# A change to a kernel

A Trainium2 kernel in raw Bass. Each change is traced through the code before it is run; then its result is given, and at the end why.

## The inputs

From the reference program:

~~~python
kernel_name = 'mk_gnn_preln_d2_gnn_r8_7b115a'
~~~

The reference program's inputs, by name, type and shape:

~~~text
x: float32 [12500, 128]
src: int32 [212500]
dst: int32 [212500]
edge_type_8: int32 [212500]
L0_gnn_W_rel: float32 [8, 128, 128]
L0_gnn_W_self: float32 [128, 128]
L0_gnn_b_conv: float32 [128]
L0_gnn_ln1_g: float32 [128]
L0_gnn_ln1_b: float32 [128]
L0_gnn_ln2_g: float32 [128]
L0_gnn_ln2_b: float32 [128]
L0_gnn_W1: float32 [128, 512]
L0_gnn_b1: float32 [512]
L0_gnn_W2: float32 [512, 128]
L0_gnn_b2: float32 [128]
L1_gnn_coeffs_t: float32 [3]
L1_gnn_lin_weight: float32 [3, 128, 128]
L1_gnn_lin_bias: float32 [3, 128]
L1_gnn_att_src: float32 [3, 1, 4, 32]
L1_gnn_att_dst: float32 [3, 1, 4, 32]
~~~

## The kernel

This version passes the check below. Parts that the changes do not touch are left out, as marked.

~~~python
import concourse.bass as bass
import numpy as np
from concourse import mybir
from contextlib import ExitStack
P = 128
N, E, D, R, H = 12500, 212500, 128, 8, 512
HEADS, HC = 4, 32
BLOCKS = -(-N // P)
TAIL_ROWS = N - (BLOCKS - 1) * P
CHUNKS = 16
GROUP = CHUNKS * P
GROUPS = -(-E // GROUP)
# ... lines 13 to 15 left out
WIDE = 14
# ... lines 17 to 22 left out
XT = D + HEADS
HD = HC + 1
RUNS = 4
MAIN = GROUPS - 1
SLOTS = 4
QUAD = 4
SHIFT = 2
AGAIN = 0
PARTS = 4
QUADS = -(-(BLOCKS + SHIFT) // QUAD)
LAG = 2
AHEAD = GROUPS // SLOTS - LAG
# ... lines 35 to 42 left out
assert AHEAD - 1 == (MAIN - 3) // SLOTS - LAG and (BLOCKS + SHIFT) % QUAD == 0 and BLOCKS % WIDE == 0 and FIRST_TURN + -(-CHUNKS // TURNS) <= WIDE and EARLY < WIDE - 4 and BLOCKS % BATCH == 0 and GROUPS % SLOTS == 0 and BLOCKS % 2 == 0 and (MAIN - 3) % SLOTS == 0
# ... lines 44 to 48 left out
def first_of(n):
    return max(n * QUAD - SHIFT, 0) if isinstance(n, int) else n * QUAD - SHIFT
# ... lines 51 to 54 left out
class Chain:
    def __init__(self, eng, sem, base=0):
        self.eng, self.sem, self.base, self.n = eng, sem, base, 0
    def step(self, ins):
        self.beside(ins)
        self.wait()
    def beside(self, ins):
        self.n += 1
        ins.then_inc(self.sem, 1)
    def wait(self):
        self.eng.wait_ge(self.sem, self.base + self.n)
class Attention:
    def __init__(self, sem, kind):
# ... lines 68 to 73 left out
        self.node_ps = sem(f"{kind}_node_ps")
# ... lines 75 to 80 left out
        self.tail_ready = sem(f"{kind}_tail_ready")
        self.pick_ready = sem(f"{kind}_pick_ready")
# ... lines 83 to 85 left out
        self.sem = sem
# ... lines 87 to 113 left out
def build(nc, x, src, dst, typ, W_rel, W_self, b_conv, g1, b1n, g2, b2n, W1, b1, W2, b2,
# ... lines 115 to 117 left out
    xt_table = dram("xt_table", (BLOCKS * P, XT))
    x_mid = dram("x_mid", (P, BLOCKS, D))
    ctx = ExitStack()
    with ctx:
        sb = lambda name, shape, dt=f32: ctx.enter_context(nc.sbuf_tensor(name, shape, dt))
        pb = lambda name, shape, dt=f32: ctx.enter_context(nc.psum_tensor(name, shape, dt))
        sem = lambda name: ctx.enter_context(nc.semaphore(name))
# ... lines 125 to 127 left out
        iota1 = sb("iota1", [P, P])
# ... lines 129 to 135 left out
        wx = sb("wx", [P, XT + HEADS])
        bx = sb("bx", [P, XT + HEADS])
# ... lines 138 to 170 left out
        A, Y, X = (sb(name, [P, QUAD, D]) for name in ("A", "Y", "X"))
# ... lines 172 to 176 left out
        G = sb("G", [P, SLOTS, CHUNKS, XT])
        onehot = sb("onehot", [P, CHUNKS, P])
        M = sb("M", [P, CHUNKS, HEADS, HD])
# ... lines 180 to 197 left out
        g_flat = G[:, :, :, :].rearrange("p s a b -> p (s a b)")
        o_flat = onehot[:, :, :].rearrange("p a b -> p (a b)")
        m_flat = M[:, :, :, :].rearrange("p c h k -> p (c h k)")
# ... lines 201 to 217 left out
        xt_sbuf = w_all[:, 0:QUAD * XT].rearrange("p (j k) -> p j k", k=XT)
        tT = Y[:, :, :].rearrange("p j d -> p (j d)")
# ... lines 220 to 223 left out
        S = agg_flat[:, 0:(BLOCKS + 1) * XT].rearrange("p (b k) -> p b k", k=XT)
# ... lines 225 to 237 left out
        ones = iota1[:, 0:1]
        quad = pb("quad", [P, 2048])
        banks = [quad[:, k * 512:k * 512 + 512] for k in range(4)] + [pb(f"bank{i}", [P, 512])[:, :] for i in range(4, 8)]
        pick_key = banks[5][:, RUNS * 2 * HEADS:RUNS * 2 * HEADS + 2 * CHUNKS].rearrange("p (k c) -> p k c", k=2)
# ... lines 242 to 244 left out
        picks = [onehot[:, :, :], m_flat[:, 0:CHUNKS * P].rearrange("p (a b) -> p a b", b=P)]
# ... lines 246 to 254 left out
            "h_norm", "h_ready", "hT_ps", "hT_sb", "xw_ps", "xwB_ps", "xwA_sb", "xwB_sb"))
        s_store = [sem(f"s_store{k}") for k in range(STORES)]
        tables_ready = [sem("tables_ready0"), sem("tables_ready1")]
        idx_ready = [sem("idx_ready0"), sem("idx_ready1")]
        gathered = [[sem(f"gathered{k}_{i}") for i in range(SLOTS)] for k in range(2)]
        last_gathered = [sem(f"last_gathered{k}") for k in range(PARTS)]
        oh_ready, agg_done, c_group = (sem(n) for n in ("oh_ready", "agg_done", "c_group"))
        again_free, again_idx, again_gathered = sem("again_free"), sem("again_idx"), sem("again_gathered")
        again_oh, again_done, c_again = sem("again_oh"), sem("again_done"), sem("c_again")
        c_dense = sem("c_dense")
        agg_set, self_rows, self_t, self_sb, self_ps, self_done = (sem(n) for n in (
            "agg_set", "self_rows", "self_t", "self_sb", "self_ps", "self_done"))
        s_xt, s_mid, s_back, mid_ready, dense_over = (sem(n) for n in ("s_xt", "s_mid", "s_back", "mid_ready", "dense_over"))
        (input_done, y_read, norm2_done, norm3_done, affine_done, gelu_done, t_ps, t_sb, up_ps, up_sb,
         down_ps, xt_ps, xt_sb) = (sem(n) for n in (
             "input_done", "y_read", "norm2_done", "norm3_done", "affine_done", "gelu_done", "t_ps", "t_sb",
             "up_ps", "up_sb", "down_ps", "xt_ps", "xt_sb"))
# ... lines 272 to 279 stand in the diff
        dve_stop, pe_stop, sp_stop, pool_stop, act_stop = (Stops(sem(f"{n}_stop")) for n in ("dve", "pe", "sp", "pool", "act"))
        def load_block(eng, g):
            return eng.value_load(plan[0:1, bass.ds(g, 1), 0:1], min_val=0, max_val=BLOCKS - 1)
        def load_count(eng):
            return eng.value_load(count[0:1, 0:1], min_val=1, max_val=GROUPS)
        def load_rest(eng, i):
            ways = eng.value_load(rest[0:1, 2, bass.ds(i, 1)], min_val=1, max_val=BLOCKS * RUNS)
            passes = eng.value_load(rest[0:1, 3, bass.ds(i, 1)], min_val=0, max_val=GROUPS * BLOCKS * RUNS)
            return ways, passes
        def rest_block(i):
            return rest[0:1, 1, bass.ds(i, 1)]
        def load_redo(eng, i):
            return eng.value_load(redo[0:1, bass.ds(i, 1)], min_val=0, max_val=BLOCKS - QUAD)
        def load_late(eng, i):
            return eng.value_load(redo[0:1, bass.ds(i, 1)], min_val=0, max_val=first_of(AHEAD) - QUAD)
        def load_redo_count(eng):
            return eng.value_load(redo_count[0:1, 0:1], min_val=1, max_val=QUADS)
        def load_rest_group(eng, i):
            return eng.value_load(rest[0:1, 0, bass.ds(i, 1)], min_val=0, max_val=GROUPS - 1)
        def load_rows(eng, lo, hi, done):
            eng.dma_start(x_res[:, lo:hi, :], x[lo * P:hi * P, :].rearrange("(b p) d -> p b d", p=P)).then_inc(done, 16)
# ... lines 301 to 305 left out
        def _(sp):
# ... lines 307 to 310 left out
            sp.dma_start(rows[:, 0, :], b_conv.rearrange("(o d) -> o d", o=1).to_broadcast([P, D])).then_inc(s_rows, 16)
# ... lines 312 to 332 left out
            def store_quad(n, lo):
                sp.wait_ge(mid_ready, n + 1)
                sp.dma_start(x_mid[:, bass.ds(lo, QUAD), :], X[:, :, :]).then_inc(s_mid, 16)
                sp.wait_ge(xt_sb, n + 1)
                sp.dma_start(xt_table.rearrange("(b p) k -> p b k", p=P)[:, bass.ds(lo, QUAD), :], xt_sbuf[:, :, :]).then_inc(s_xt, 16)
            store_quad(0, first_of(0))
            sp.wait_ge(s_mid, 16)
            sp.wait_ge(s_xt, 16)
            for n in range(1, AHEAD):
                store_quad(n, first_of(n))
            sp.wait_ge(s_mid, 16 * AHEAD)
            sp.wait_ge(s_xt, 16 * AHEAD)
            sp.wait_ge(s_plan, 2)
            n = load_redo_count(sp)
            with sp.Fori(0, n) as i:
                store_quad(i + AHEAD, load_redo(sp, i))
            sp.wait_ge(s_xt, n * 16 + 16 * AHEAD)
            sp.sem_inc(tables_ready[1], 1)
            sp.wait_ge(s_mid, n * 16 + 16 * AHEAD)
            sp.wait_ge(dense_over, 1)
            for lo in range(0, BLOCKS, 2 * WIDE):
                hi = min(lo + 2 * WIDE, BLOCKS)
                sp.dma_start(x_res[:, lo:hi, :], x_mid[:, lo:hi, :]).then_inc(s_back, 16)
# ... lines 356 to 372 stand in the diff
            g = nc.gpsimd
            g.memset(ident[:, :], 0.0).then_inc(s_ident, 1)
            pool.wait_ge(s_ident, 1)
            g.affine_select(out=ident[:, :], in_=ident[:, :], compare_op=ALU.not_equal, fill=1.0, base=0,
                            pattern=[[-1, P]], channel_multiplier=1).then_inc(s_ident, 1)
            pool.wait_ge(s_ident, 2)
            for tile, fill in ((src_raw, 0), (typ_raw, 0), (dst_raw, -1)):
                g.memset(tile[96:GROUPS, LAST:], fill).then_inc(s_edges_set, 1)
            pool.wait_ge(s_edges_set, 3)
            g.memset(x_res[:, BLOCKS - 1:, :], 0.0).then_inc(s_const, 1)
            g.memset(agg[:, BLOCKS:, :], 0.0).then_inc(s_const, 1)
            g.memset(rstd_all[:, BLOCKS:], 0.0).then_inc(s_const, 1)
            g.memset(shift_all[:, BLOCKS:], 0.0).then_inc(s_const, 1)
            g.memset(idx_all[:, GROUPS:, :], 0).then_inc(s_const, 1)
            pool.wait_ge(h_norm, 2)
            pool.wait_ge(s_edges, 16 * 9)
# ... lines 389 to 399 left out
            g.iota(iota1[:, :], pattern=[[1, P]], base=1, channel_multiplier=0,
# ... lines 401 to 411 left out
            def gather(table, s, width, done):
                for c in range(CHUNKS):
                    g.indirect_dma_start(out=G[:, s, c, 0:width], out_offset=None, in_=table,
                                         in_offset=bass.IndirectOffsetOnAxis(ap=idx[:, s, c:c + 1], axis=0)).then_inc(done, 16)
# ... lines 416 to 434 left out
            for gr in range(2 * SLOTS - 1, MAIN - 1):
                first_gather(gr)
            pool.wait_ge(idx_ready[0], MAIN)
            pool.wait_ge(agg_done, MAIN - SLOTS)
            pool_stop(pool)
            for c in range(CHUNKS):
                g.indirect_dma_start(out=G[:, seat(MAIN - 1), c, 0:D], out_offset=None, in_=rel_table,
                                     in_offset=bass.IndirectOffsetOnAxis(ap=idx[:, seat(MAIN - 1), c:c + 1], axis=0)).then_inc(last_gathered[c * PARTS // CHUNKS], 16)
# ... lines 443 to 445 left out
            with pool.Fori(0, n) as i:
# ... lines 447 to 449 left out
                gather(xt_table, MAIN % SLOTS, XT, rest_gathered)
            def att_gather(gr, s, first=False):
                pool.wait_ge(idx_ready[1], gr + 1)
                if not first:
                    pool.wait_ge(groups.msg_ready, (gr - SLOTS) * 3 + 3)
                    pool.wait_ge(groups.tail_ready, gr - SLOTS + 1)
                elif s == MAIN % SLOTS:
                    pool.wait_ge(rest_free, n + 1)
                pool_stop(pool)
                gather(xt_table, s, XT, gathered[1][s])
            for s in range(SLOTS):
                att_gather(s, s, True)
            for i in range(0, (MAIN - SLOTS) // SLOTS):
                for s in range(SLOTS):
                    att_gather(i * SLOTS + s + SLOTS, s)
            for gr in range((MAIN // SLOTS) * SLOTS, MAIN):
                att_gather(gr, gr % SLOTS)
        @block.scalar
        def _(act):
# ... lines 469 to 474 left out
            def load_ahead(i, j):
# ... lines 476 to 480 left out
                if j == WIDE - 1 and i + 3 == ROUNDS:
                    act.dma_start(x_res[0:TAIL_ROWS, BLOCKS - 1, :], x[(BLOCKS - 1) * P:N, :]).then_inc(s_x[ROUNDS - 1], 16)
            def load_weights(i, j):
# ... lines 484 to 490 left out
                for k, v in enumerate((g1, b1n, b2)):
                    if (i, j) == (2, 4 * k):
                        act.dma_start(rows[:, k + 1, :], v.rearrange("(o d) -> o d", o=1).to_broadcast([P, D])).then_inc(s_load, 16)
                if (i, j) == (3, 0):
                    act.dma_start(coef[:, :], coeffs.rearrange("(o d) -> o d", o=1).to_broadcast([P, 3])).then_inc(s_load, 16)
# ... lines 496 to 524 left out
            for i in range(ROUNDS):
                for j in range(WIDE):
# ... lines 527 to 533 left out
                    if j == BATCH:
                        a.activation(agg[:, i * WIDE:(i + 1) * WIDE, :], rows[:, 0:1, :].to_broadcast([P, WIDE, D]), ACT.Copy).then_inc(agg_set, 1)
# ... lines 536 to 538 left out
            def next_indices(k, gr, s, done):
                act.wait_ge(gathered[k][s], done)
# ... lines 541 to 566 left out
            def input_norm(n, lo):
                if not isinstance(n, int) or n:
                    act.wait_ge(xt_ps, n)
                act_stop(act)
                for j in range(QUAD):
                    a.activation(Y[:, j, :], row_of(x_res, lo, j), ACT.Relu,
                                 bias=shift_all[:, bass.ds(lo + j, 1)], scale=rstd_all[:, bass.ds(lo + j, 1)]).then_inc(input_done, 1)
            def first_gelu(n):
                act.wait_ge(affine_done, n + 1)
                a.activation(A[:, :, :], A[:, :, :], ACT.Gelu).then_inc(gelu_done, 1)
# ... lines 577 to 580 left out
            def forward(n):
                act.wait_ge(y_read, n + 1)
                turned(n, 0, ACT.Copy)
                if not isinstance(n, int) or n:
# ... lines 585 to 594 left out
            def quad_scalar(n, lo, last, own):
                if not last:
                    load_indices(n * SLOTS + (LAG + 1) * SLOTS)
                if own:
                    if not isinstance(n, int) or n:
                        act.wait_ge(s_xt, n * 16)
                    self_scalar(n, QUAD)
                    if last:
                        self_scalar(n + 1, BLOCKS - AHEAD * QUAD)
# ... lines 604 to 610 left out
                if not last and n < AHEAD - 2:
# ... lines 612 to 614 left out
            for n in range(1, AHEAD - 1):
                quad_scalar(n, first_of(n), False, True)
            quad_scalar(AHEAD - 1, first_of(AHEAD - 1), True, True)
            n = load_redo_count(act)
            with act.Fori(0, n) as i:
                quad_scalar(i + AHEAD, load_redo(act, i), True, False)
            act.wait_ge(last_gathered[PARTS - 1], 16 * CHUNKS // PARTS)
            act.wait_ge(idx_turned, 1)
            first_indices(1, range(MAIN % SLOTS))
            def att_scalar(kind, n, k, s):
# ... lines 625 to 630 left out
                if kind is groups and (not isinstance(n, int) or n):
# ... lines 632 to 634 left out
                a.activation(M[:, :, :, HC:HD].rearrange("p c h o -> p c (h o)"), z[:, :, :], ACT.Exp).then_inc(kind.wcol_ready, 1)
                act.wait_ge(kind.wcol_ready, n + 1)
                act_stop(act)
                for c in range(ACT_FROM, CHUNKS):
                    for hd in range(HEADS):
                        ins = a.activation(M[:, c, hd, 0:HC], G[:, s, c, hd * HC:(hd + 1) * HC], ACT.Copy, scale=M[:, c, hd, HC:HD])
                ins.then_inc(kind.tail_ready, 1)
            def listed_index(i, free):
# ... lines 643 to 645 left out
                a.copy(idx[:, MAIN % SLOTS, :], idx_all[:, bass.ds(group, 1), :].rearrange("p a c -> p (a c)")).then_inc(rest_idx, 1)
# ... lines 647 to 649 left out
            a.activation(S, ident4[:, :, :].rearrange("p (o h) e -> p o (h e)", o=1)[:, :, 0:XT].to_broadcast([P, BLOCKS + 1, XT]), ACT.Copy,
                         scale=0.0).then_inc(state_set, 1)
            with act.Fori(0, n) as i:
                ways, passes = load_rest(act, i)
                with act.Fori(0, ways) as u:
                    att_scalar(listed, passes + u, 1, MAIN % SLOTS)
# ... lines 656 to 658 left out
            first_indices(1, range(MAIN % SLOTS, SLOTS))
            att_scalar(groups, 0, 0, 0)
            next_indices(1, 0, 0, 16 * CHUNKS)
            for i in range(0, (MAIN - 3) // SLOTS):
                for s in range(SLOTS):
                    gr = i * SLOTS + s + 1
                    att_scalar(groups, gr, (s + 1) % 2, (s + 1) % SLOTS)
                    next_indices(1, gr, (s + 1) % SLOTS, i * (16 * CHUNKS) + 16 * CHUNKS * (1 + (s + 1) // SLOTS))
            for gr in (MAIN - 2, MAIN - 1):
                att_scalar(groups, gr, gr % 2, gr % SLOTS)
        @block.vector
        def _(dve):
# ... lines 671 to 684 left out
            def norm_columns(c, i, done, lo=0, hi=WIDE):
                c.beside(v.tensor_copy(rstd_all[:, bass.ds(i * WIDE + lo, hi - lo)], rs[:, lo:hi]))
                c.step(v.scalar_tensor_tensor(shift_all[:, bass.ds(i * WIDE + lo, hi - lo)], mv[:, lo:hi, 0], -1.0, rs[:, lo:hi], ALU.mult, ALU.mult))
                dve.sem_inc(done, 1)
# ... lines 689 to 702 left out
            dve_stop(dve)
# ... lines 704 to 710 left out
            dve_stop(dve)
# ... lines 712 to 721 left out
            def more_stats(i, j):
                base = i * WIDE_STEPS + FIRST_STEPS
                if j < 4:
                    lo, hi = (0, 4, 8, 12, WIDE)[j:j + 2]
                    if j == 0:
                        dve.wait_ge(s_x[i + 1], 16 * (WIDE // BATCH + (1 if i + 2 == ROUNDS else 0)))
                        dve_stop(dve)
                    for k in range(lo, hi - 1):
                        block_stats(i + 1, k)
                    ins = v.bn_stats(stats[:, hi - 1, :], x_res[:, bass.ds((i + 1) * WIDE + hi - 1, 1), :].rearrange("p a d -> p (a d)"))
                    if j == 3:
                        Chain(dve, c_dve, base).beside(ins)
                if j == 4:
                    dve.wait_ge(c_dve, base + 1)
                    dve_stop(dve)
                if j in (4, 5):
                    for k in range((j - 4) * (WIDE // 2), (j - 3) * (WIDE // 2)):
                        ins = v.bn_aggr(mv[:, k, :], stats[:, k, :])
                    Chain(dve, c_dve, base).beside(ins)
                if j == 6:
                    dve.wait_ge(c_dve, base + 3)
                    dve_stop(dve)
# ... lines 744 to 749 left out
            def turned(b, s, turns):
                dve.wait_ge(hT_ps, b + 1)
                dve_stop(dve)
                for n, k in enumerate(turns):
                    piece = banks[7 * s][:, P + n * GROUPS:P + (n + 1) * GROUPS]
                    ins = v.tensor_copy(idx_all[:, 0:GROUPS, :].rearrange("p g c -> p c g")[:, k, :], piece)
                    if k == CHUNKS - 1:
                        ins.then_inc(idx_set, 1)
# ... lines 758 to 784 left out
            for q in range(CHUNKS // 4):
                dve.wait_ge(dst_ps, q + 1)
                dve_stop(dve)
                ch.beside(v.tensor_copy(dst16[:, :, :].rearrange("p g c -> p c g")[:, 4 * q:4 * q + 4, :],
                                        banks[DST_BANKS[q]][:, 0:4 * GROUPS].rearrange("p (c g) -> p c g", c=4)))
            ch.beside(v.tensor_reduce(spanc[:, 1:2], dst_flat, AX.X, ALU.max))
            ch.beside(v.tensor_reduce(spanc[:, 0:1], dst_flat[:, 0:LAST], AX.X, ALU.min))
            ch.beside(v.tensor_reduce(spanc[:, 4:5], dst_flat[:, LAST:], AX.X, ALU.min))
            ch.step(v.tensor_scalar(spanc[:, 5:6], iotap[0:GROUPS, :], float(GROUPS - 1), float(1 << 20), ALU.is_equal, ALU.mult))
# ... lines 794 to 827 left out
            c.beside(v.tensor_scalar(spanc[:, 11:12], iotap[0:GROUPS, :], float(MAIN), None, ALU.is_equal))
# ... lines 829 to 840 left out
            base_ps = banks[1][:, 0:GROUPS].rearrange("p (g o) -> p g o", o=1).to_broadcast([P, GROUPS, CHUNKS])
# ... lines 842 to 845 left out
            c.beside(v.memset(nkey_all[:, MAIN:, :], 0.0))
            dve.wait_ge(s_setpe, 2)
            c.step(v.tensor_reduce(spanc[:, 4:5], banks[0][0:GROUPS, 0:P], AX.X, ALU.max))
# ... lines 849 to 854 left out
            c.step(v.tensor_scalar(quad_col[:, 1:2], iotap[0:QUADS, :], float(AHEAD), None, ALU.is_ge))
# ... lines 856 to 862 left out
            c.beside(v.tensor_scalar(compact4, iota[0:QUADS, 0:QUADS], quad_col[:, 1:2], quad_col[:, 0:1], ALU.is_equal, ALU.mult))
            c.step(v.tensor_scalar(compact, iota[0:GROUPS, 0:GROUPS], spanc[:, 8:9], spanc[:, 6:7], ALU.is_equal, ALU.mult))
# ... lines 865 to 878 left out
            def pick_nodes(key_ps, k, picked=oh_ready):
                v.tensor_tensor(picks[k], iota1[:, :].rearrange("p (o e) -> p o e", o=1).to_broadcast([P, CHUNKS, P]),
                                key_ps.rearrange("p (c o) -> p c o", o=1).to_broadcast([P, CHUNKS, P]), ALU.is_equal).then_inc(picked, 1)
# ... lines 882 to 884 left out
            def add_sums(c, n, g, first, k, summed=agg_done):
                dve.wait_ge(summed, n + 1)
                dve_stop(dve)
# ... lines 888 to 908 left out
            ch.beside(v.tensor_copy(wx[:, :], banks[4][:, 0:XT + HEADS]))
            ch.beside(v.tensor_copy(bx[:, :], banks[4][:, XT + HEADS:2 * (XT + HEADS)]))
            ch.beside(v.tensor_tensor(b1col[:, :], b1col[:, :], banks[4][:, 2 * (XT + HEADS):2 * (XT + HEADS) + H // P], ALU.add))
            ch.step(v.tensor_scalar(w1[:, :], w1[:, :], cols[:, 0:1], None, ALU.mult))
            dve.sem_inc(s_setdve, 1)
            def norm_stats(c, k, row):
                stats_steps(nc, c, dve_stop, [row(j) for j in range(QUAD)], stats, mv[:, 0:QUAD, :], var[:, 0:QUAD], tmp[:, 0:QUAD],
                            rstd3[k][:, :], shift3[k][:, :])
                dve_stop(dve)
            def norm_row(k, j, row):
                return v.tensor_scalar(A[:, j, :], row, rstd3[k][:, j:j + 1], shift3[k][:, j:j + 1], ALU.mult, ALU.add)
            rows_ps = lambda k: row_ps[:, k:k + 1, :].to_broadcast([P, QUAD, D])
            quad_chain = lambda n, done: Chain(dve, c_dense, n * DENSE + done)
# ... lines 922 to 928 left out
            def quad_affine(n):
                c = quad_chain(n, STATS_STEPS + QUAD)
                dve_stop(dve)
                c.step(v.tensor_tensor(A[:, :, :], A[:, :, :], rows_ps(0), ALU.mult))
                v.tensor_tensor(A[:, :, :], A[:, :, :], rows_ps(1), ALU.add).then_inc(affine_done, 1)
            def quad_second(n, lo):
                c = quad_chain(n, STATS_STEPS + QUAD + 1)
                if not isinstance(n, int) or n:
                    dve.wait_ge(s_mid, n * 16)
                dve_stop(dve)
                c.beside(v.tensor_tensor(X[:, :, :], x_res[:, bass.ds(lo, QUAD), :], rows_ps(2), ALU.add))
                dve.wait_ge(gelu_done, n + 1)
                dve.wait_ge(input_done, n * QUAD + QUAD)
                dve_stop(dve)
                c.step(v.tensor_tensor(Y[:, :, :], Y[:, :, :], A[:, :, :], ALU.add))
                norm_stats(c, 1, lambda j: Y[:, j, :])
                for j in range(QUAD):
                    norm_row(1, j, Y[:, j, :]).then_inc(norm2_done, 1)
                v.tensor_tensor(X[:, :, :], X[:, :, :], Y[:, :, :], ALU.add).then_inc(y_read, 1)
            def quad_third(n):
# ... lines 949 to 951 left out
                dve_stop(dve)
                c.step(v.tensor_tensor(X[:, :, :], X[:, :, :], banks[3][:, :].rearrange("p (j d) -> p j d", d=D), ALU.add))
                dve.sem_inc(mid_ready, 1)
                norm_stats(c, 2, lambda j: X[:, j, :])
                for j in range(QUAD):
                    norm_row(2, j, X[:, j, :]).then_inc(norm3_done, 1)
            def quad_out(n, lo):
                c = quad_chain(n, STATS_STEPS * 3 + QUAD + 4)
                dve.wait_ge(xt_ps, n + 1)
                dve_stop(dve)
                for h in range(2):
                    both = banks[4 - h][:, 0:2 * (XT + HEADS)].rearrange("p (j k) -> p j k", k=XT + HEADS)
                    bias = bx[:, :].rearrange("p (o k) -> p o k", o=1).to_broadcast([P, 2, XT + HEADS])
                    v.tensor_tensor(am[:, bass.ds(lo + 2 * h, 2), 0:HEADS], both[:, :, XT:], bias[:, :, XT:], ALU.add)
                    c.beside(v.tensor_tensor(xt_sbuf[:, 2 * h:2 * h + 2, :], both[:, :, 0:XT], bias[:, :, 0:XT], ALU.add))
# ... lines 967 to 969 left out
            def group_step(g, k, more):
                c = Chain(dve, c_group, g * 3 + (1 if isinstance(g, int) and g == MAIN - 1 else 2))
# ... lines 972 to 974 left out
            def self_add(m, count):
                dve.wait_ge(self_ps, m + 1)
                dve_stop(dve)
# ... lines 978 to 980 left out
            def add_listed():
                RPASS, RHEAD = 15, 2
                n = load_count(dve)
                with dve.Fori(0, n) as i:
# ... lines 985 to 988 left out
                    dve_stop(dve)
                    c.beside(v.memset(place[:, :], 0.0))
                    c.step(v.tensor_scalar(rel0[:, :], row_of(dst16, group), pick(base_all), -(P - 1) / 2, ALU.subtract, ALU.add))
                    dve_stop(dve)
                    with dve.Fori(0, ways) as u:
                        c = Chain(dve, c_again, (passes + u) * RPASS + i * RHEAD + RHEAD)
                        c.beside(v.scalar_tensor_tensor(rel[:, :], place[:, 0:1].to_broadcast([P, CHUNKS]), -float(P), rel0[:, :], ALU.mult, ALU.add))
                        c.beside(v.tensor_tensor(here[:, :], place[0:1, 0:1], rest_block(i), ALU.add))
                        c.beside(v.tensor_scalar(fresh[:, :], row_of(nkey_all, group), 0.0, None, ALU.is_equal))
                        c.step(v.tensor_scalar(low[:, :], row_of(dst16, group), P - 1, None, ALU.bitwise_and))
                        dve_stop(dve)
# ... lines 1000 to 1003 left out
                        c.step(v.scalar_tensor_tensor(rest_key, place[:, 1:2].to_broadcast([P, CHUNKS]), 0.0, nkey[:, :], ALU.is_equal, ALU.mult))
# ... lines 1005 to 1010 left out
                        c.step(v.scalar_tensor_tensor(place[:, 1:2], place[:, 2:3], 0.0, place[:, 1:2], ALU.is_equal, ALU.mult))
# ... lines 1012 to 1023 left out
            def turn_tables():
                dve.wait_ge(idx_ready[0], MAIN)
                v.scalar_tensor_tensor(nkey_all[:, :, :], run_all[:, :, :], float(RUNS), nkey_all[:, :, :], ALU.is_lt, ALU.mult).then_inc(c_prep, 1)
                v.tensor_scalar(idx_all[:, :, :], idx_all[:, :, :], 3, None, ALU.arith_shift_right).then_inc(idx_turned, 1)
            def quad_vector(n):
# ... lines 1029 to 1031 left out
                quad_first(n, first_of(n))
# ... lines 1033 to 1035 left out
                quad_second(n, first_of(n))
                group_step(g + 3, 1, True)
                quad_third(n)
                quad_out(n, first_of(n))
            def last_vector(n):
# ... lines 1041 to 1043 left out
                self_add(n + 1, BLOCKS - AHEAD * QUAD)
                quad_first(n, first_of(n))
                quad_affine(n)
                quad_second(n, first_of(n))
# ... lines 1048 to 1050 left out
                quad_out(n, first_of(n))
                group_step(g + 2, 0, False)
            quad_vector(0)
            for n in range(1, AHEAD - 1):
                quad_vector(n)
            last_vector(AHEAD - 1)
            n = load_redo_count(dve)
            with dve.Fori(0, n) as i:
                lo = load_redo(dve, i)
                m = i + AHEAD
# ... lines 1061 to 1069 left out
            def prepare(kind, c, nk, run, k):
                c0 = c.n
                c.beside(v.tensor_copy(pick_key[:, k, :], nk))
                c.step(v.tensor_tensor(in_run[:, k, :, :], run.rearrange("p (o c) -> p o c", o=1).to_broadcast([P, RUNS, CHUNKS]),
                                       iota[:, 0:RUNS].rearrange("p (j o) -> p j o", o=1).to_broadcast([P, RUNS, CHUNKS]), ALU.is_equal))
                c.beside(v.tensor_scalar(off_run[:, k, :, :], in_run[:, k, :, :], 1.0, BIG, ALU.subtract, ALU.mult))
                c.step(v.tensor_tensor(keyed, in_run[:, k, :, :], nk.rearrange("p (o c) -> p o c", o=1).to_broadcast([P, RUNS, CHUNKS]), ALU.mult))
                c.step(v.tensor_reduce(slot_key[:, :], keyed, AX.X, ALU.max))
# ... lines 1078 to 1082 left out
            def scores(kind, c, s, k, landed):
                c0 = c.n
                dve.wait_ge(*landed)
                dve_stop(dve)
                c.step(v.tensor_tensor(cand, G[:, s, :, D:XT].rearrange("p c (o h) -> p o h c", o=1).to_broadcast([P, RUNS, HEADS, CHUNKS]),
                                       off_run[:, k, :, :].rearrange("p j (o c) -> p j o c", o=1).to_broadcast([P, RUNS, HEADS, CHUNKS]), ALU.add))
                c.step(v.tensor_reduce(top[:, :, :], cand, AX.X, ALU.max))
                dve.sem_inc(kind.top_ready, 1)
                assert c.n - c0 == STEPS["scores"]
            def nodes(kind, c, n, g, first):
                c0 = c.n
                state = [am[:, bass.ds(first + w, 1), :].rearrange("p a c -> p (a c)") for w in range(2)]
                both = Z[:, 2:4, :].rearrange("p a h -> p (a h)")
                pick = lambda tile, w: tile[:, w, bass.ds(g, 1)]
                c.step(v.tensor_scalar(both, state[0], pick(sel, 0), None, ALU.mult))
                c.step(v.scalar_tensor_tensor(both, state[1], pick(sel, 1), both, ALU.mult, ALU.add))
                dve.wait_ge(kind.max_ps, n + 1)
                dve_stop(dve)
                c.step(v.tensor_reduce(tops[:, :], quad[:, :].rearrange("p (j h e) -> p h j e", j=RUNS, h=HEADS), AX.XY, ALU.max))
                c.step(v.tensor_tensor(Z[:, 4, :], Z[:, 3, :], tops[:, :], ALU.max))
                c.step(v.tensor_tensor(Z[:, 0:2, :], Z[:, 3:5, :], Z[:, 2:3, :].to_broadcast([P, 2, HEADS]), ALU.add))
                c.step(v.scalar_tensor_tensor(Z[:, 0:2, :], Z[:, 0:2, :], 0.2, Z[:, 0:2, :], ALU.mult, ALU.max))
                dve.sem_inc(kind.node_ready, 1)
                for w in range(2):
                    c.beside(v.scalar_tensor_tensor(state[w][:, HEADS:], Z[:, 4, :], pick(pen, w), state[w][:, HEADS:], ALU.add, ALU.max))
                c.step(v.tensor_tensor(diff[:, :], Z[:, 0, :], Z[:, 1, :], ALU.subtract))
                for w in range(2):
                    c.beside(v.tensor_scalar(fade_arg[:, w, :], diff[:, :], pick(sel, w), None, ALU.mult))
# ... lines 1111 to 1116 stand in the diff
                dve_stop(dve)
                c.step(v.tensor_tensor(prod, in_run[:, k, :, :].rearrange("p j (c o) -> p c o j", o=1).to_broadcast([P, CHUNKS, 2 * HEADS, RUNS]),
                                       banks[5][:, 0:RUNS * 2 * HEADS].rearrange("p (j o q) -> p o q j", o=1, q=2 * HEADS).to_broadcast([P, CHUNKS, 2 * HEADS, RUNS]),
                                       ALU.mult))
                c.step(v.tensor_reduce(edge[:, :, :], prod, AX.X, ALU.add))
                c.step(v.tensor_tensor(z[:, :, :], G[:, s, :, D:XT], edge[:, :, HEADS:], ALU.add))
                c.step(v.scalar_tensor_tensor(z2[:, :, :], z[:, :, :], 0.2, z[:, :, :], ALU.mult, ALU.max))
                c.step(v.tensor_tensor(z2[:, :, :], z2[:, :, :], edge[:, :, 0:HEADS], ALU.subtract))
                c.step(v.tensor_scalar(z[:, :, :], z2[:, :, :], 0.0, None, ALU.min))
# ... lines 1126 to 1133 stand in the diff
                for lo, hi in zip(SLICES, SLICES[1:]):
                    v.tensor_tensor(M[:, lo:hi, :, 0:HC], G[:, s, lo:hi, 0:D].rearrange("p c (h k) -> p c h k", h=HEADS),
                                    banks[7][:, lo * HEADS:hi * HEADS].rearrange("p (c h o) -> p c h o", h=HEADS, o=1).to_broadcast([P, hi - lo, HEADS, HC]),
                                    ALU.mult).then_inc(kind.msg_ready, 1)
            def merge(kind, c, n, g, first, k):
                c0 = c.n
                dve.wait_ge(kind.fade_ready, n + 1)
                dve.wait_ge(kind.sum_ps, n + 1)
                dve_stop(dve)
                both = S[:, bass.ds(first, 2), :].rearrange("p b (h k) -> p (b h) k", h=HEADS)
                c.step(v.tensor_tensor(both, both, fade[:, k, :, :].rearrange("p w (h o) -> p (w h) o", o=1).to_broadcast([P, 2 * HEADS, HD]), ALU.mult))
                for w in range(2):
                    row = S[:, bass.ds(first + w, 1), :].rearrange("p a c -> p (a c)")
                    c.beside(v.scalar_tensor_tensor(row, banks[6][:, 0:XT], sel[:, w, bass.ds(g, 1)], row, ALU.mult, ALU.add))
                c.wait()
                assert c.n - c0 == STEPS["merge"]
            at = lambda gr: Chain(dve, c_att, gr * PASS + START)
            START = STEPS["prep"] * 2 + STEPS["scores"]
# ... lines 1152 to 1155 left out
            with dve.Fori(0, n) as i:
# ... lines 1157 to 1160 left out
                dve_stop(dve)
                c.beside(v.memset(place[:, :], 0.0))
                c.step(v.tensor_scalar(rel0[:, :], row_of(dst16, group), pick(base_all), -(P - 1) / 2, ALU.subtract, ALU.add))
                dve_stop(dve)
                with dve.Fori(0, ways) as u:
                    c = Chain(dve, c_list, (passes + u) * RPASS + i * RHEAD + RHEAD)
                    c.beside(v.scalar_tensor_tensor(rel[:, :], place[:, 0:1].to_broadcast([P, CHUNKS]), -float(P), rel0[:, :], ALU.mult, ALU.add))
                    c.beside(v.scalar_tensor_tensor(runs[:, :], place[:, 1:2].to_broadcast([P, CHUNKS]), -float(RUNS), row_of(run_all, group), ALU.mult, ALU.add))
                    c.beside(v.tensor_tensor(here[:, :], place[0:1, 0:1], rest_block(i), ALU.add))
                    c.step(v.tensor_scalar(low[:, :], row_of(dst16, group), P - 1, None, ALU.bitwise_and))
                    dve_stop(dve)
                    first = dve.value_load(here[0:1, 0:1], min_val=0, max_val=BLOCKS - 1)
                    c.beside(v.tensor_tensor(dist[:, :], rel[:, :], rel[:, :], ALU.mult))
                    c.beside(v.tensor_scalar(fresh[:, :], row_of(nkey_all, group), 0.0, None, ALU.is_equal))
# ... lines 1175 to 1181 left out
                    slot = MAIN % SLOTS
# ... lines 1183 to 1192 left out
                    c.step(v.scalar_tensor_tensor(place[:, 1:2], place[:, 2:3], 0.0, place[:, 1:2], ALU.is_equal, ALU.mult))
                    assert c.n == RPASS, c.n
                dve.sem_inc(rest_free, 1)
            c = Chain(dve, c_att)
            for gr in range(2):
                prepare(groups, c, row_of(nkey_all, gr), row_of(run_all, gr), gr % 2)
            scores(groups, c, 0, 0, (gathered[1][0], 16 * CHUNKS))
            assert c.n == START
            def finish(n, lo, tile, stored):
                f = S[:, bass.ds(lo, QUAD), :].rearrange("p b (h k) -> p b h k", h=HEADS)
                c = Chain(dve, c_fin, n * 3)
                if stored is not None:
                    dve.wait_ge(s_out, stored)
                dve_stop(dve)
                c.step(v.tensor_scalar(inv[:, :, :], f[:, :, :, HC:HD].rearrange("p b h o -> p b (h o)"), 1e-16, None, ALU.add))
                c.step(v.reciprocal(inv[:, :, :], inv[:, :, :]))
                c.step(v.tensor_tensor(tile[:, :, :].rearrange("p b (h k) -> p b h k", h=HEADS), f[:, :, :, 0:HC],
                                       inv[:, :, :].rearrange("p b (h o) -> p b h o", o=1).to_broadcast([P, QUAD, HEADS, HC]), ALU.mult))
# ... lines 1211 to 1221 stand in the diff
            prepare(groups, c, row_of(nkey_all, 2), row_of(run_all, 2), 0)
            MISSED = STEPS["merge"]
            def four_rounds(i, done):
                last = load_block(dve, i * SLOTS)
                for s in range(SLOTS):
                    gr = i * SLOTS + s + 1
                    c = Chain(dve, c_att, gr * PASS + START - MISSED)
                    first = load_block(dve, gr)
                    round_of(c, gr, (s + 1) % SLOTS, (s + 1) % 2, first, last,
                             (gathered[1][(s + 2) % SLOTS], i * (16 * CHUNKS) + 16 * CHUNKS * (1 + (s + 2) // SLOTS)), done if s == 1 else None)
                    prepare(groups, c, row_of(nkey_all, gr + 2), row_of(run_all, gr + 2), (s + 1) % 2)
                    assert c.n == PASS
                    last = first
            for i in range(0, LAG):
                four_rounds(i, None)
            dve.wait_ge(s_back, 16 * -(-BLOCKS // (2 * WIDE)))
            four_rounds(LAG, 0)
            for i in range(LAG + 1, (MAIN - 3) // SLOTS):
                four_rounds(i, i - LAG)
            for gr in (MAIN - 2, MAIN - 1):
                c = Chain(dve, c_att, gr * PASS + START - MISSED - (STEPS["prep"] if gr == MAIN - 1 else 0))
                last, first = load_block(dve, gr - 1), load_block(dve, gr)
# ... lines 1244 to 1254 stand in the diff
            pe.wait_ge(s_ident, 2)
            pe.wait_ge(s_weights, 32)
            pe_stop(pe)
            def turn_rows(b, s, turns):
                pe.wait_ge(h_ready, b + 1)
                if turns:
                    pe.wait_ge(edges_ready, 4)
                    pe_stop(pe)
                for n, k in enumerate(turns):
                    t.transpose(banks[7 * s][:, P + n * GROUPS:P + (n + 1) * GROUPS], by_chunk(key_flat, k),
                                ident[0:GROUPS, 0:GROUPS])
                t.transpose(banks[7 * s][:, 0:P], hs[:, s, :], ident[:, :]).then_inc(hT_ps, 1)
            def products(b, s):
                pe.wait_ge(hT_sb, b + 1)
                pe.wait_ge(xwA_sb, b + 1)
                pe.wait_ge(xwB_sb, b + 1)
# ... lines 1271 to 1282 left out
            for q in range(CHUNKS // 4):
# ... lines 1284 to 1287 left out
                for c in range(4):
                    ins = t.transpose(banks[DST_BANKS[q]][:, c * GROUPS:(c + 1) * GROUPS], by_chunk(dst_flat, 4 * q + c), ident[0:GROUPS, 0:GROUPS])
                ins.then_inc(dst_ps, 1)
# ... lines 1291 to 1295 left out
            t.matmul(banks[1][:, 0:GROUPS], spanc[:, 0:1].to_broadcast([GROUPS, P]), ident[0:GROUPS, 0:GROUPS], start=True, stop=True).then_inc(s_setpe, 1)
# ... lines 1297 to 1308 left out
            t.matmul(banks[2][:, 128:128 + ng], spanc[:, 4:5].to_broadcast([ng, P]), ident[0:ng, 0:ng], start=True, stop=True).then_inc(s_setpe, 1)
            def add_edges(n, s, k, landed, picked=oh_ready, summed=agg_done):
                pe.wait_ge(picked, n + 1)
                for c in range(CHUNKS):
                    if c % (CHUNKS // len(landed)) == 0:
                        pe.wait_ge(*landed[c * len(landed) // CHUNKS])
                        pe_stop(pe)
                    ins = t.matmul(banks[5 + k][:, 0:D], picks[k][:, c, :], G[:, s, c, 0:D], start=(c == 0), stop=(c == CHUNKS - 1))
                ins.then_inc(summed, 1)
# ... lines 1318 to 1324 left out
            def add_group(g):
                landed = [(gathered[0][seat(g)], use_of(g) * (16 * CHUNKS))]
                if g == MAIN - 1:
                    landed = [(last_gathered[k], 16 * CHUNKS // PARTS) for k in range(PARTS)]
                add_edges(g, seat(g), g % 2, landed)
# ... lines 1330 to 1333 left out
            t.matmul(banks[4][:, 0:XT + HEADS], wcomb, a8, start=True, stop=True)
            t.matmul(banks[4][:, XT + HEADS:2 * (XT + HEADS)], bcomb[:, 0:1].to_broadcast([P, P]), a8, start=True, stop=True)
            for c in range(H // P):
                ins = t.matmul(banks[4][:, 2 * (XT + HEADS) + c:2 * (XT + HEADS) + c + 1], w1[:, c * P:(c + 1) * P], cols[:, 1:2], start=True, stop=True)
            ins.then_inc(s_setpe, 1)
# ... lines 1339 to 1344 left out
            def flip(done, count):
                pe.wait_ge(done, count)
                pe_stop(pe)
                for j in range(QUAD):
                    ins = t.transpose(banks[0][:, j * P:(j + 1) * P], A[:, j, :], ident[:, :])
                ins.then_inc(t_ps, 1)
            def up(c):
                t.matmul(banks[1 + c % 2][:, :], w1[:, c * P:(c + 1) * P], tT, start=True, stop=True).then_inc(up_ps, 1)
            def down(n, c):
                pe.wait_ge(up_sb, n * (H // P) + c + 1)
                for j in range(QUAD):
                    ins = t.matmul(banks[3][:, j * D:(j + 1) * D], hid[:, c % 2, j * P:(j + 1) * P], w2[:, c, :],
                                   start=(c == 0 and j == 0), stop=(c == H // P - 1 and j == QUAD - 1))
                return ins
# ... lines 1359 to 1369 left out
            def project(n):
                flip(norm3_done, n * QUAD + QUAD)
                pe.wait_ge(t_sb, n * 2 + 2)
                for j in range(QUAD):
                    ins = t.matmul(banks[4 - j // 2][:, (j % 2) * (XT + HEADS):(j % 2 + 1) * (XT + HEADS)], tT[:, j * P:(j + 1) * P], wx[:, :],
                                   start=True, stop=True)
                ins.then_inc(xt_ps, 1)
            def self_tensor(m, count):
                pe.wait_ge(self_rows, m * QUAD + count)
                pe_stop(pe)
                for j in range(count):
                    ins = t.transpose(banks[0][:, j * P:(j + 1) * P], self_row[:, j, :], ident[:, :])
                ins.then_inc(self_t, 1)
                pe.wait_ge(self_sb, m + 1)
                pe_stop(pe)
                for j in range(count):
                    ins = t.matmul(banks[1][:, j * D:(j + 1) * D], self_col[:, j * P:(j + 1) * P], w_self, start=True, stop=True)
                ins.then_inc(self_ps, 1)
# ... lines 1388 to 1396 left out
            def last_tensor(n):
# ... lines 1398 to 1401 left out
                self_tensor(n + 1, BLOCKS - AHEAD * QUAD)
# ... lines 1403 to 1406 left out
            for n in range(0, AHEAD - 1):
                quad_tensor(n)
            last_tensor(AHEAD - 1)
            n = load_redo_count(pe)
            with pe.Fori(0, n) as i:
                forward(i + AHEAD)
                project(i + AHEAD)
            def maxima(kind, n, k):
# ... lines 1415 to 1418 left out
                pe.wait_ge(kind.top_ready, n + 1)
                pe_stop(pe)
                for j in range(RUNS):
                    for hd in range(HEADS):
                        ins = t.matmul(banks[j][:, hd * P:(hd + 1) * P], top[:, j, hd:hd + 1].to_broadcast([P, P]), ident[:, :],
                                       start=False, stop=(hd == HEADS - 1))
                ins.then_inc(kind.max_ps, 1)
            def turn_miss(kind, n, k):
                for j in range(RUNS):
                    ins = t.transpose(banks[4][:, j * 64:j * 64 + 64].bitcast(bf16), miss[:, k, j, :], ident4[:, 0, :])
                ins.then_inc(kind.hit_ps, 1)
            def to_slots(kind, n):
                pe.wait_ge(kind.hit_sb, n + 1)
                pe.wait_ge(kind.node_ready, n + 1)
                pe_stop(pe)
                for j in range(RUNS):
                    ins = t.matmul(banks[5][:, j * 2 * HEADS:(j + 1) * 2 * HEADS], hit[:, j, :], Z[:, 1:3, :].rearrange("p a h -> p (a h)"), start=True, stop=True)
                ins.then_inc(kind.node_ps, 1)
            def sums(kind, n):
                pe.wait_ge(kind.pick_ready, n + 1)
                pe.wait_ge(kind.wcol_ready, n + 1)
                pe_stop(pe)
                for c in range(CHUNKS):
                    if c in SLICES[:-1]:
                        pe.wait_ge(kind.msg_ready, n * 3 + SLICES.index(c) + 1)
                        pe_stop(pe)
# ... lines 1445 to 1451 stand in the diff
                if more:
                    maxima(groups, gr + 1, 1 - k)
                    turn_miss(groups, gr + 1, 1 - k)
                sums(groups, gr)
            pe.wait_ge(s_plan, 2)
            n = load_count(pe)
            with pe.Fori(0, n) as i:
                ways, passes = load_rest(pe, i)
                with pe.Fori(0, ways) as u:
                    m = passes + u
                    maxima(listed, m, 1)
                    turn_miss(listed, m, 1)
                    to_slots(listed, m)
                    sums(listed, m)
            maxima(groups, 0, 0)
            turn_miss(groups, 0, 0)
            round_of(0, 0, True)
            for i in range(0, (MAIN - 3) // SLOTS):
                for s in range(SLOTS):
                    round_of(i * SLOTS + s + 1, (s + 1) % 2, True)
            for gr in (MAIN - 2, MAIN - 1):
                round_of(gr, gr % 2, gr + 1 < MAIN)
# ... lines 1474 to 1476 left out
def kernel(**inputs):
# ... lines 1478 to 1487 left out
    out = nc.dram_tensor("out_0", (N, D), _mybir.dt.float32, kind="ExternalOutput").ap()
# ... lines 1489 to 1491 left out
~~~

## The check

Each version is built for the chip and then run in the instruction-level simulator with its race detector on. The run must end, and the outputs must be finite and agree with the reference within bounds. A version can fail by a data race, a semaphore race, a deadlock, NaN or inf, wrong values, a read of memory that it has not written, or a refusal by the build. The simulator fills memory that was never written with NaN and refuses most reads of bytes that still belong to an earlier tile.

## Change 1, to the kernel above

~~~diff
--- before.py
+++ after.py
@@ -272,8 +272,12 @@
         idx_turned, state_set, c_att, c_list, c_prep = (sem(n) for n in ("idx_turned", "state_set", "c_att", "c_list", "c_prep"))
         groups, listed = Attention(sem, "group"), Attention(sem, "listed")
         rest_free, rest_idx, rest_gathered = sem("rest_free"), sem("rest_idx"), sem("rest_gathered")
-        fin_done, s_out, c_fin = sem("fin_done"), sem("s_out"), sem("c_fin")
+        fin_done, s_out, s_last, c_fin = sem("fin_done"), sem("s_out"), sem("s_last"), sem("c_fin")
         DST_BANKS = (3, 6, 4, 5)
+        def last_pick(gr):
+            return G[:, (gr - 2) % SLOTS, :, :].rearrange("p a b -> p (a b)")[:, 0:CHUNKS * P].rearrange("p (a b) -> p a b", b=P)
+        def is_last(kind, gr):
+            return kind is groups and isinstance(gr, int) and gr >= MAIN - 2
         def turns_of(b):
             n = (b - FIRST_TURN) * TURNS
             return [k for k in range(n, n + TURNS) if 0 <= k < CHUNKS]
@@ -356,17 +360,20 @@
             def store_out(n, lo, tile):
                 sp.wait_ge(fin_done, n + 1)
                 sp.dma_start(out[bass.ds(lo * P, QUAD * P), :].rearrange("(b p) d -> p b d", p=P), tile[:, :, :]).then_inc(s_out, 16)
+            def store_last():
+                tail = BLOCKS - 1 - first_of(AHEAD)
+                sp.wait_ge(fin_done, AHEAD + 1)
+                sp.dma_start(out[first_of(AHEAD) * P:(BLOCKS - 1) * P, :].rearrange("(b p) d -> p b d", p=P), X[:, 0:tail, :]).then_inc(s_last, 16)
+                sp.dma_start(out[(BLOCKS - 1) * P:N, :], X[0:TAIL_ROWS, tail, :]).then_inc(s_last, 16)
             store_out(0, first_of(0), A)
             for n in range(1, AHEAD):
                 store_out(n, first_of(n), A)
             n = load_redo_count(sp)
+            store_last()
             with sp.Fori(0, n) as i:
-                store_out(i + AHEAD, load_late(sp, i + 1), Y)
-            sp.wait_ge(fin_done, n + (AHEAD + 1))
-            tail = BLOCKS - 1 - first_of(AHEAD)
-            sp.dma_start(out[first_of(AHEAD) * P:(BLOCKS - 1) * P, :].rearrange("(b p) d -> p b d", p=P), X[:, 0:tail, :]).then_inc(s_out, 16)
-            sp.dma_start(out[(BLOCKS - 1) * P:N, :], X[0:TAIL_ROWS, tail, :]).then_inc(s_out, 16)
-            sp.wait_ge(s_out, n * 16 + 16 * (AHEAD + 2))
+                store_out(i + (AHEAD + 1), load_late(sp, i + 1), Y)
+            sp.wait_ge(s_out, n * 16 + 16 * AHEAD)
+            sp.wait_ge(s_last, 32)
             sp_stop(sp)
         @block.gpsimd
         def _(pool):
@@ -1111,6 +1118,9 @@
                 c.wait()
                 dve.sem_inc(kind.fade_asked, 1)
                 assert c.n - c0 == STEPS["nodes"], c.n - c0
+            def pick_edges(kind, out, k):
+                v.tensor_tensor(out, iota1[:, :].rearrange("p (o e) -> p o e", o=1).to_broadcast([P, CHUNKS, P]),
+                                pick_key[:, k, :].rearrange("p (c o) -> p c o", o=1).to_broadcast([P, CHUNKS, P]), ALU.is_equal).then_inc(kind.pick_ready, 1)
             def edges(kind, c, n, s, k, late):
                 c0 = c.n
                 dve.wait_ge(kind.node_ps, n + 1)
@@ -1126,8 +1136,8 @@
                 dve.sem_inc(kind.z_ready, 1)
                 assert c.n - c0 == STEPS["edges"]
                 late()
-                v.tensor_tensor(onehot[:, :, :], iota1[:, :].rearrange("p (o e) -> p o e", o=1).to_broadcast([P, CHUNKS, P]),
-                                pick_key[:, k, :].rearrange("p (c o) -> p c o", o=1).to_broadcast([P, CHUNKS, P]), ALU.is_equal).then_inc(kind.pick_ready, 1)
+                if not is_last(kind, n):
+                    pick_edges(kind, onehot[:, :, :], k)
                 dve.wait_ge(kind.pick_ready, n + 1)
                 dve.wait_ge(kind.w_ready, n + 1)
                 dve_stop(dve)
@@ -1211,11 +1221,18 @@
                 v.tensor_tensor(tile[:, :, :], tile[:, :, :], x_res[:, bass.ds(lo, QUAD), :], ALU.add).then_inc(fin_done, 1)
             def round_of(c, gr, s, k, first, last, landed, done=None):
                 nodes(groups, c, gr, gr, first)
-                if done is not None:
+                last_round = isinstance(gr, int) and gr == MAIN - 1
+                if done is not None and not last_round:
                     finish(done, first_of(done), A, done * 16 if not isinstance(done, int) or done else None)
+                if landed and is_last(groups, gr + 1):
+                    dve.wait_ge(groups.tail_ready, gr)
+                    dve_stop(dve)
+                    pick_edges(groups, last_pick(gr + 1), 1 - k)
                 if landed:
                     scores(groups, c, (s + 1) % SLOTS, 1 - k, landed)
                 edges(groups, c, gr, s, k, (lambda: merge(groups, c, gr - 1, gr - 1, last, 1 - k)) if last is not None else (lambda: None))
+                if done is not None and last_round:
+                    finish(done, first_of(done), A, done * 16)
             first = load_block(dve, 0)
             c = at(0)
             round_of(c, 0, 0, 0, first, None, (gathered[1][1], 16 * CHUNKS))
@@ -1244,11 +1261,11 @@
                 round_of(c, gr, gr % SLOTS, gr % 2, first, last,
                          (gathered[1][(gr + 1) % SLOTS], 16 * CHUNKS * ((gr + 1) // SLOTS + 1)) if gr + 1 < MAIN else None,
                          AHEAD - 1 if gr == MAIN - 1 else None)
+            n = load_redo_count(dve)
             merge(groups, c, MAIN - 1, MAIN - 1, first, (MAIN - 1) % 2)
-            n = load_redo_count(dve)
+            finish(AHEAD, first_of(AHEAD), X, None)
             with dve.Fori(0, n) as i:
-                finish(i + AHEAD, load_late(dve, i + 1), Y, i * 16 + 16 * AHEAD)
-            finish(n + AHEAD, first_of(AHEAD), X, None)
+                finish(i + (AHEAD + 1), load_late(dve, i + 1), Y, i * 16 + 16 * AHEAD)
         @block.tensor
         def _(pe):
             t = nc.tensor
@@ -1445,7 +1462,7 @@
                     if c == ACT_FROM:
                         pe.wait_ge(kind.tail_ready, n + 1)
                         pe_stop(pe)
-                    ins = t.matmul(banks[6][:, 0:XT], onehot[:, c, :], M[:, c, :, :].rearrange("p h k -> p (h k)"), start=(c == 0), stop=(c == CHUNKS - 1))
+                    ins = t.matmul(banks[6][:, 0:XT], (last_pick(n) if is_last(kind, n) else onehot)[:, c, :], M[:, c, :, :].rearrange("p h k -> p (h k)"), start=(c == 0), stop=(c == CHUNKS - 1))
                 ins.then_inc(kind.sum_ps, 1)
             def round_of(gr, k, more):
                 to_slots(groups, gr)
~~~

### Trace

**Step 1. The hunks.**
- Hunk 1 adds semaphore `s_last`, view `last_pick(gr)` over G slot `(gr-2) % SLOTS`, and predicate `is_last`.
- Hunk 2 (SP) stores the last quad from X on `s_last`, ahead of the redo loop. The redo loop shifts to `fin_done` index `AHEAD+1+i`.
- Hunk 3 adds `pick_edges`: it reads `pick_key` (bank 5), writes `out`, and increments `pick_ready`.
- Hunk 4 makes `edges` skip its pick for the last two groups.
- Hunk 5 (`round_of`, DVE) issues that pick one round earlier, after a wait on `tail_ready`. It also moves the last round's `finish` behind `edges`.
- Hunk 6 (DVE tail) runs `finish(AHEAD, …, X)` before the redo loop.
- Hunk 7 (PE) makes `sums` read `last_pick(n)` for the last two groups.

**Step 2. Numbers.** BLOCKS = 98, GROUPS = 104, MAIN = 103, AHEAD = 24, first_of(24) = 94, and `tail` = 97 − 94 = 3. The attention loops are Python ranges, so `gr` is an int. The last `four_rounds` has i = 24 and covers gr = 97..100; 101 and 102 follow. `is_last` holds for 101 and 102.

**Step 3. Do the output semaphores still add up?** SP stores n = 0..23 on `s_out`, reaching 384. `store_last` waits for `fin_done` ≥ 25, and DVE's 25th `finish` is now `finish(AHEAD, …, X, None)`. Redo trip 0 waits for `fin_done` ≥ 26, which DVE's `finish(25, …, Y, 384)` supplies; trip 1 waits for 27. Before rewriting Y, DVE waits for `s_out` ≥ 384 + 16i, so store i−1 has landed. The final waits are 16n + 384 on `s_out` and 32 on `s_last`, from two DMAs of 16 each. The counts agree.

**Step 4. Do the redo stores overlap the last quad's store in DRAM?** `load_late` has a maximum of 94 − 4 = 90, hence blocks 90..93 at most, against 94..97. They are disjoint. A redo store over an earlier A store of the same rows follows the DVE wait for 384. `c_fin` bases are 3n, and the order 23, 24, 25… keeps them monotonic.

**Step 5. Does the moved `finish(23)` see a stable S?** It now follows merge(101), which ends in `c.wait()`. Its own S reads are in `c.step` calls, so they finish before merge(102) writes S. It waits for `s_out` ≥ 368, the earlier A store. `finish(24)` comes after merge(102), which also ends in a wait. This closes.

**Step 6. Is the borrowed G slot free and large enough?** A slot holds 16·132 = 2112 floats per partition, and the view takes 2048. Pick 101 uses slot 99 % 4 = 3 and pick 102 uses slot 0. The last gathers into those slots are groups 99 and 100; groups 101 and 102 go to slots 1 and 2. ACT's reads of group 99 end with `tail_ready` = 100, and `dve.wait_ge(groups.tail_ready, gr)` at gr = 100 asks for exactly that. DVE's own reads of group 99 precede on its strict FIFO queue, with the waited steps of nodes(100) between them. At gr = 101 the wait is 101, covering group 100. The slots are free, and PE's operand is SBUF with 128 columns, which is legal.

**Step 7. Does the early increment upset `pick_ready`?** Before round 100 the count is 100. Pick 101 makes it 101, before pick 100 makes it 102. PE's sums(100) waits for 101, which the wrong pick can meet. However, at the first slice it also waits for `msg_ready` ≥ 301. The message multiplies for 100 come behind pick 100 on DVE, so `onehot` is written by then. All increments are from one engine in a fixed order. sums(101) waits for 102 and sums(102) for 103, both after their picks. The guard has become weaker, but `msg_ready` still covers the data.

**Step 8. Can the new wait deadlock?** DVE in round 100 waits for att_scalar(99)'s tail. From the printed lines that needs z and the `wcol` column of group 99, which round 99 already supplied. Nothing printed there depends on scores(101). The first lines of `att_scalar` are left out. No cycle is visible.

**Step 9. What does the hoisted pick read, and who else uses that bank?** `pick_key = banks[5][:, RUNS*2*HEADS : …]` is columns 32..63 of bank 5. The operand for 101 is `pick_key[:, 1, :]`, written by prepare(101) at the end of round 99, so the contents are right. For 102 it is half 0, written by prepare(102) at the end of round 100.

PE's `to_slots` writes `banks[5][:, j*2*HEADS:(j+1)*2*HEADS]`, which is columns 0..31 of the same bank. The M side of each matmul is `hit[:, j, :]`, while DVE's pick spans all 128 partitions, so they share quadrants.

What orders to_slots(100) against pick 101? In round 100, nodes(100) executes `dve.sem_inc(kind.node_ready, 1)`, raising it to 101. PE's `to_slots` waits for `hit_sb` ≥ 101 and `node_ready` ≥ 101, then writes bank 5 and increments `node_ps`. DVE goes on after nodes(100) to the `tail_ready` wait and then `pick_edges(groups, last_pick(101), 1)`. DVE's wait `dve.wait_ge(kind.node_ps, n + 1)` is in `edges`, after the pick and after `scores`. So the pick is issued between `node_ready` and the `node_ps` wait.

**Step 10. Could another edge close that window?** PE reaches to_slots(100) after sums(99), which waits for `msg_ready` ≥ 300 and `tail_ready` ≥ 100; both precede the pick. `hit_sb` is not incremented in any DVE function printed for the round (nodes, scores, edges, merge); its producer's lines are left out, and a wait there on a later DVE event is not shown. In the other direction, `tail_ready` ≥ 100 comes from ACT and says nothing about to_slots(100). Neither order is established.

In the old placement the pick stood in `edges(n)`, after `node_ps` ≥ n+1 and before nodes(n+1) released `to_slots(n+1)`. That kept bank 5 to one engine at a time. prepare's write to `pick_key` keeps this placement.

The Trainium skill's PSUM page says that accesses by two different engines to one bank and quadrant collide even at disjoint columns, and that the hardware neither arbitrates nor stalls. The columns 0..31 and 32..63 being separate therefore does not help.

**Step 11. Round 101.** The same pattern repeats: nodes(101) releases to_slots(101), and pick 102 reads bank 5 before DVE's `node_ps` ≥ 102 wait. In round 102 `landed` is None, so there is no early pick.

**Step 12. Weighing.** Output stores, slot reuse, semaphore totals and S ordering all hold. One fault stands: in rounds 100 and 101 DVE reads bank 5 for the hoisted pick while PE may be writing bank 5 in `to_slots`, with no semaphore between them. The forecast is a PSUM bank conflict reported as a data race, first at pick 101. The remaining doubt is whether an unseen `hit_sb` dependency or a byte-level view of the bank spares it.

Verdict before the run: it fails with a data race (chance of passing: 12 in 100).

### Result

The version failed with a data race.

~~~text
PsumBankConflict: PSUM bank conflict (core 0): DVE READ(bank5) and the earlier PE WRITE(bank5) both use PSUM bank 5, partitions 0-31, and nothing orders them: the earlier instruction is PE instruction #7477 and engine DVE is only synchronized with PE instructions through #7453.
Prior Instruction I-48729 :  PE Matmult out=[dt.float32@bank5_set+24:[[512, 128], [1, 8]]] in=[dt.float32@Z_set+4:[[20, 128], [1, 8]], dt.float32@w_all_set+896:[[1152, 128], [1, 128]]] start_tensor_calc=True stop_tensor_calc=True tile_size=(128, 128) tile_position=(0, 0)  update:S[group_node_ps]++1
Current Instruction I-38219 : DVE TensorTensor out=[dt.float32@G_set+6336:[[8448, 128], [1, 2048]]] in=[dt.float32@iota1_set:[[128, 128], [0, 16], [1, 128]], dt.float32@bank5_set+48:[[512, 128], [1, 16], [0, 128]]] op=AluOpType.is_equal  update:S[group_pick_ready]++1
~~~

## Trying a fix

Step 9 found this. DVE I-38219 is the hoisted pick, reading `pick_key` at column 48 of bank 5; PE #7477, I-48729, is a `to_slots` matmul writing columns 24..31, while DVE is synchronized only through PE #7453. The pick needs `node_ps` ≥ gr + 1 first.

~~~diff
--- before.py
+++ after.py
@@ -1227,4 +1227,5 @@
                 if landed and is_last(groups, gr + 1):
                     dve.wait_ge(groups.tail_ready, gr)
+                    dve.wait_ge(groups.node_ps, gr + 1)
                     dve_stop(dve)
                     pick_edges(groups, last_pick(gr + 1), 1 - k)
~~~

Both early picks now follow the last bank 5 matmul of `to_slots(gr)`, and `to_slots(gr + 1)` cannot start before the next `node_ready`. PE runs `to_slots(gr)` before `maxima(gr + 1)`, so the wait needs no `scores(gr + 1)` from PE's side. No count or space changes. The left-out `hit_sb` producer could still close a cycle, though that is unlikely, and the weaker `pick_ready` guard at group 100 rests on `msg_ready`. Chance of passing: 85 in 100.

The patched version failed with a data race.

~~~text
RaceCondition: Single-core race (core 0)
WRITE(bank5) without proper synchronization with prior op READ(bank5) which is DVE instruction #7008, but this WRITE is only synchronized with DVE instructions through #7007.
Prior Instruction I-38263 : DVE TensorTensor wait:S[c_att]>=3139 out=[dt.float32@onehot_set:[[2048, 128], [1, 2048]]] in=[dt.float32@iota1_set:[[128, 128], [0, 16], [1, 128]], dt.float32@bank5_set+32:[[512, 128], [1, 16], [0, 128]]] op=AluOpType.is_equal  update:S[group_pick_ready]++1
Current Instruction I-38270 : DVE TensorCopy out=[dt.float32@bank5_set+32:[[512, 128], [1, 16]]] in=[dt.bfloat16@nkey_all_set+1632:[[1664, 128], [1, 16]]]  update:S[c_att]++1
~~~

### A second try, on top of the first

The first try's cause was right, and its fault is gone; another now shows. I-38270 is `prepare`'s copy for group 102 in round 100, writing `pick_key` half 0 (column 32). Pick 100, I-38263 or DVE #7008, reads that half; DVE is synchronized only through #7007. The wait in `edges`, `pick_ready` ≥ n + 1 = 101, used to count pick 100. The hoisted `pick_edges` puts pick 101 first, so pick 101 makes 101 and pick 100 makes 102. Step 7 weighed this order only for PE and missed the overwrite by `prepare`. The order of picks is 101, 100, 102, so the count owed is 102 for group 100 and 103 for 101 and 102. PE's wait in `sums` has the same slip, masked there by `msg_ready`; one helper gives both waits their count.

~~~diff
--- before.py
+++ after.py
@@ -279,4 +279,6 @@
         def is_last(kind, gr):
             return kind is groups and isinstance(gr, int) and gr >= MAIN - 2
+        def picks_due(kind, n):
+            return min(n + 2, MAIN) if is_last(kind, n + 1) else n + 1
         def turns_of(b):
             n = (b - FIRST_TURN) * TURNS
@@ -1139,5 +1141,5 @@
                 if not is_last(kind, n):
                     pick_edges(kind, onehot[:, :, :], k)
-                dve.wait_ge(kind.pick_ready, n + 1)
+                dve.wait_ge(kind.pick_ready, picks_due(kind, n))
                 dve.wait_ge(kind.w_ready, n + 1)
                 dve_stop(dve)
@@ -1454,5 +1456,5 @@
                 ins.then_inc(kind.node_ps, 1)
             def sums(kind, n):
-                pe.wait_ge(kind.pick_ready, n + 1)
+                pe.wait_ge(kind.pick_ready, picks_due(kind, n))
                 pe.wait_ge(kind.wcol_ready, n + 1)
                 pe_stop(pe)
~~~

For group 100 DVE now waits for 102, so pick 100 has read bank 5 before `prepare` overwrites it. Each awaited pick is issued before DVE's wait, and PE reaches `sums(101)` only after `scores(102)`, behind pick 102, so no cycle is seen. The total of 103 is reached and other groups keep n + 1. The remaining risk is a further fault in the moved `finish` or in the borrowed G slots, where later waited DVE steps appear to cover reuse. Chance of passing: 86 in 100.

The patched version passed the check.

The first patched run shows the `node_ps` wait clearing the bank conflict at pick 101. The second passes with both corrections, though the patched version was not run on a chip. It cures both faults; what it gives up is the overlap of early picks and following `scores` with `to_slots(gr)`. The PE half of `picks_due` was not tested alone. "Masked there by `msg_ready`" is reasoning, not a run's result. The second try's count for group 101 is more than is owed: pick 101 is the one that raises `pick_ready` to 101, so the old 102 was already enough there. The 103 asks for pick 102 as well, which DVE has issued before its own wait and which PE already has behind it through `maxima(groups, 102, ...)`. Only group 100 needed a new count.

## Why change 1 failed

Two rules decide the case. The first is in the Trainium skill's PSUM page: two different engines must not use one bank and quadrant together, disjoint columns included. Before the change, the pick stood after the `node_ps` wait in `edges` and before the next `node_ready`, which kept PE out of the whole bank.

The second is about counting. A wait for at least a count proves only that enough increments have arrived, so moving another increment ahead of the awaited one, with the count unchanged, can let the wait pass without it. Before the change, picks rose in group order, and `pick_ready` ≥ n + 1 in `edges(n)` meant that pick n had read `pick_key`; `prepare` could then reuse the half. The check asks for that completed read before the buffer is reused, even when reader and writer are both on DVE.

A chip could be harmed by the first fault: the page measures such overlap as `PSUM_COLLISION`, with reads mostly returning wrong data. The second fault is shown only by the race detector; no run here tells whether a chip would give wrong data from it.

The trace in hindsight. Steps 9 and 10 decided the first fault, and the first message settles step 10's doubt about the left-out `hit_sb` producer: it supplied no order.

Step 7 holds for PE's data but is incomplete. It did not ask who else waits on `pick_ready`. DVE's own `dve.wait_ge(kind.pick_ready, n + 1)` in `edges(100)` asks for 101, which pick 101 meets early, and nothing else held `prepare` back. Step 12 therefore counted one fault too few, with semaphore totals that add up but a wait that no longer meant the right pick.

Step 8 rested partly on left-out lines; the patched version keeps that `tail_ready` wait and ends. Step 11's second conflict was not reported by a run of its own; the same new wait covers it.

To carry over. When a PSUM read is hoisted past a wait, find which engine that wait kept out of the whole bank, and check that the new position waits for that engine's completion, even if the columns differ. If the hoisted instruction increments a semaphore, recount every wait on it, those of its own engine included.
